# A change to a kernel

A Trainium2 kernel in raw Bass. Each change is traced through the code before it is run; then its result is given, and at the end why.

## The inputs

The reference program's inputs, by name, type and shape:

~~~text
dense_ctx: float32 [512, 16]
ids: int32 [512, 39]
tbl_0: float32 [1000, 16]
tbl_1: float32 [12500, 16]
tbl_2: float32 [1000, 16]
tbl_3: float32 [12500, 16]
tbl_4: float32 [12500, 16]
tbl_5: float32 [12500, 16]
tbl_6: float32 [125000, 16]
tbl_7: float32 [1250, 16]
tbl_8: float32 [125000, 16]
tbl_9: float32 [12500, 16]
tbl_10: float32 [1250, 16]
tbl_11: float32 [12500, 16]
tbl_12: float32 [125000, 16]
tbl_13: float32 [12500, 16]
tbl_14: float32 [1000, 16]
tbl_15: float32 [125000, 16]
tbl_16: float32 [125000, 16]
tbl_17: float32 [1000, 16]
tbl_18: float32 [1250, 16]
tbl_19: float32 [1250, 16]
tbl_20: float32 [125000, 16]
tbl_21: float32 [1000, 16]
tbl_22: float32 [125000, 16]
tbl_23: float32 [12500, 16]
tbl_24: float32 [125000, 16]
tbl_25: float32 [12500, 16]
tbl_26: float32 [1250, 16]
tbl_27: float32 [12500, 16]
tbl_28: float32 [12500, 16]
tbl_29: float32 [1000, 16]
tbl_30: float32 [1000, 16]
tbl_31: float32 [12500, 16]
tbl_32: float32 [125000, 16]
tbl_33: float32 [1000, 16]
tbl_34: float32 [1000, 16]
tbl_35: float32 [12500, 16]
tbl_36: float32 [1250, 16]
tbl_37: float32 [12500, 16]
tbl_38: float32 [125000, 16]
W_top1: float32 [272, 512]
b_top1: float32 [512]
W_top2: float32 [512, 256]
b_top2: float32 [256]
W_top3: float32 [256, 1]
L0_rec_W0: float32 [1521, 128]
L0_rec_W1: float32 [4992, 128]
~~~

## The kernel

This version passes the check below. Parts that the changes do not touch are left out, as marked.

~~~python
from contextlib import ExitStack
import concourse.bass as bass
from concourse import mybir
F32 = mybir.dt.float32
F32R = mybir.dt.float32r
BF16 = mybir.dt.bfloat16
F16 = mybir.dt.float16
I32 = mybir.dt.int32
ALU = mybir.AluOpType
ACT = mybir.ActivationFunctionType
P = 128
B, NF, D, O = 512, 39, 16, 128
CTX, H1, H2 = 16, 512, 256
TILE = 128
TILES = B // TILE
PAIRS = NF * (NF + 1) // 2
KT = -(-PAIRS // P)
REM = PAIRS - (KT - 1) * P
LEAP = 32
R = 3 * NF
COLS = 512
GROUPS = TILE * D // COLS
GB = COLS // D
BB = P // D
SUB = GB // BB
HALVES = 2
HB = BB // HALVES
HP = P // HALVES
MX = NF + 1
SELS = KT + 1
GS = TILES * GROUPS
M1, M2 = H1 // P, H2 // P
STEP = KT
BACK = STEP - 1
ROWS0 = 2 * NF
TURNED = R + BACK
EARLY = 32
CHUNKS = 4
NR = 9
NL = 2
NE = 2
CH = GS * CHUNKS
LOOK_P = 125
LOOK_T = 2
LOOK_S = 8
MID_S = 10
PARTS = 3
UNREAD = 8
def tiles_of(i):
    return (0,) if i == 0 else (2 * i - 1, 2 * i)
def right_index(c):
    return c // CHUNKS * (CHUNKS - 1) + max(c % CHUNKS - 1, 0)
def right_chunk(rc):
    return rc // (CHUNKS - 1) * CHUNKS + 1 + rc % (CHUNKS - 1)
def turns_first(q):
    return q % GROUPS == GROUPS - 1 and q < GS - 1
L2_SHARE = 6
def layer2_part(c):
    t, i = c // (GROUPS * CHUNKS) - 1, c % (GROUPS * CHUNKS) - (CHUNKS + 1)
    if t < 0 or t == TILES - 1 or i < 0:
        return None
    m0 = i * L2_SHARE
    return (t, m0, min(m0 + L2_SHARE, NF)) if m0 < NF else None
def mlp_tile(q):
    return q // GROUPS - 1 if q % GROUPS == GROUPS - 1 and q >= GROUPS else None
def turn_entries():
    tile = [[("tile", t, b) for b in range(4)] for t in range(TILES)]
    e = [[("e", q, 0)] for q in range(GS)]
    z = [[("z", q, j) for j in range(SUB)] for q in range(GS)]
    out = tile[0]
    for q in range(GS):
        out = out + (tile[q // GROUPS + 1] if turns_first(q) else []) + (z[q - 1] if q else []) + e[q]
    return out + z[GS - 1]
def field(m):
    return (m - BACK) % NF
def cin_tower(nc, A, out):
    ctx = ExitStack()
    with ctx:
        def sb(name, shape, dt=F32):
            return ctx.enter_context(nc.sbuf_tensor(name, shape, dt))
        def sem(name):
            return ctx.enter_context(nc.semaphore(name))
        def windows(ap, offset, *dims):
            return bass.AP(ap.tensor, ap.offset + offset, [ap.ap[0]] + [list(d) for d in dims])
# ... lines 85 to 87 left out
        looked = [look + mid, look]
        def in_banks(t):
            ends = [0, NL1, NL1 + NM][:len(looked) - t + 1]
            cuts = sorted(set(range(0, ends[-1], 4)) | set(ends))
            return [(n0 // 4, n0 % 4 * TILE, n0, n1) for n0, n1 in zip(cuts, cuts[1:])]
        def gathered(t, f0, f1):
            return sum(1 for f in range(f0, f1) if t >= LOOK_T or f not in looked[t])
        ident = sb("ident", [P, P])
# ... lines 96 to 105 left out
        wt1_ctx = sb("wt1_ctx", [CTX, H1])
        wt2 = sb("wt2", [P, M1, H2])
        wt3 = sb("wt3", [P, M2])
        b1 = sb("b1", [P, M1])
        b2 = sb("b2", [P, M2])
        ctx_t = sb("ctx_t", [CTX, B])
        ids = sb("ids", [P, TILES, NF], I32)
        emb = sb("emb", [P, NE, NF * D])
        ext = sb("ext", [P, D, TURNED])
        turned_room = [sb(f"turned{p}", [P, GROUPS, COLS]) for p in range(2)]
        turned = [there[0:TURNED, :, :] for there in turned_room]
        left = [sb(f"left{p}", [R, COLS]) for p in range(NL)]
        prod0 = [sb(f"prod0{p}", [ROWS0, COLS]) for p in range(2)]
        right_all = sb("right", [P, NR * 2, COLS])
        right = [right_all[:, 2 * p:2 * p + 2, :] for p in range(NR)]
        x1_sb = [sb(f"x1_sb{p}", [P, SUB, O]) for p in range(2)]
        diag = [sb(f"diag{p}", [P, SUB, HB, MX]) for p in range(2)]
        z_all = sb("z_sb", [P, 2, MX, TILE])
        z_sb = [z_all[:, p] for p in range(2)]
# ... lines 125 to 140 left out
        from_ctx = sb("from_ctx", [P, M1, B])
# ... lines 142 to 159 left out
        w0_parts = sb("w0_parts", [P, KT, 2, O], F32R)
        place_all = sb("place", [P, 3, STEP * R], F32R)
        place = [place_all[:, p, :] for p in range(3)]
        bank = [ctx.enter_context(nc.psum_tensor(f"bank{n}", [P, 512], F32)) for n in range(8)]
        ps_x = bank[0:2]
        ps_turn = bank[2:5]
        ps_mlp = bank[5]
        ps_left = bank[6:8]
        ps_place = [bank[n][0:R, :].rearrange("r (k h o) -> r k h o", k=2, o=O) for n in range(4)]
        ps_look_ids = bank[4:8]
        ps_look = bank[4:6]
        ps_mid = bank[6]
        ps_fields = bank[0]
        ps_ctx = bank[1]
        ps_last1 = [bank[n][:, 0:TILE] for n in (6, 7, 0, 1)]
        ps_last2 = bank[2:2 + M2]
        ps_last_y = bank[4]
        turn_order = turn_entries()
        def turn_bank(*entry):
            return ps_turn[turn_order.index(entry) % 3]
        def x_bank(q):
            return ps_x[q % 2]
        s_ids = sem("s_ids")
        s_look_tbl = sem("s_look_tbl")
# ... lines 184 to 197 left out
        s_look_ids_sb = sem("s_look_ids_sb")
        s_look_hot = sem("s_look_hot")
        s_look = sem("s_look")
        s_look_emb = sem("s_look_emb")
# ... lines 202 to 205 left out
        s_ctx_in = sem("s_ctx_in")
# ... lines 207 to 215 left out
        s_ones = sem("s_ones")
        s_gather_early = [sem(f"s_gather_early{t}") for t in range(TILES)]
        s_gather = [sem(f"s_gather{t}") for t in range(TILES)]
        s_ext = sem("s_ext")
        s_turn = sem("s_turn")
        s_turned_a = sem("s_turned_a")
        s_turned_d = sem("s_turned_d")
        s_left_in = [sem(f"s_left_in{p}") for p in range(NL)]
        s_right_in = [sem(f"s_right_in{p}") for p in range(NR)]
        s_left_ps = sem("s_left_ps")
        s_shift = sem("s_shift")
        s_left_first = sem("s_left_first")
        s_prod = sem("s_prod")
        s_l1 = sem("s_l1")
        s_x1 = sem("s_x1")
        s_m = sem("s_m")
        s_diag = sem("s_diag")
        s_z = sem("s_z")
        s_z_sb = sem("s_z_sb")
        s_r2 = sem("s_r2")
        s_r2_sb = sem("s_r2_sb")
        s_ctx = sem("s_ctx")
        s_from_ctx = sem("s_from_ctx")
# ... lines 239 to 244 left out
        s_y_sb = sem("s_y_sb")
# ... lines 246 to 248 left out
        def _(sp):
            sp.dma_start(ids[:, :, :], A["ids"].rearrange("(t p) f -> p t f", p=P)).then_inc(s_ids, 16)
            sp.dma_start(ident[:, :], A["ident"]).then_inc(s_ident, 16)
            sp.dma_start(sel[:, :, :], A["sel"][0:NF, :, :].bitcast(BF16)).then_inc(s_sel, 16)
            sp.dma_start(w0, A["w0"].rearrange("p k o -> p (k o)")).then_inc(s_w0, 16)
            sp.dma_start(w0_mirror, A["w0_mirror"].rearrange("p k o -> p (k o)")).then_inc(s_w0, 16)
            for n, f in enumerate(look):
                sp.dma_start(look_tbl[:, n, :, :], A[f"tbl_{f}"].rearrange("(p s) d -> p s d", s=LOOK_S)).then_inc(s_look_tbl, 16)
            for n, f in enumerate(mid):
                sp.dma_start(mid_tbl[:, n, :, :], A[f"tbl_{f}"].rearrange("(p s) d -> p s d", s=MID_S)).then_inc(s_mid_tbl, 16)
            sp.dma_start(wt1_ctx[:, :], A["wt1_ctx"]).then_inc(s_ctx_in, 16)
            sp.dma_start(ctx_t[:, :], A["ctx_t"]).then_inc(s_ctx_in, 16)
            sp.dma_start(b1[:, :], A["b1"]).then_inc(s_ctx_in, 16)
            sp.dma_start(w1[:, :, :], A["w1"]).then_inc(s_w1, 16)
            sp.dma_start(wt1[:, :, :], A["wt1"]).then_inc(s_wt, 16)
            sp.dma_start(wt2[:, :, :], A["wt2"]).then_inc(s_wt, 16)
            sp.dma_start(wt3[:, :], A["wt3"]).then_inc(s_wt, 16)
            sp.dma_start(b2[:, :], A["b2"]).then_inc(s_wt, 16)
            def load_left(q):
                t, g = divmod(q, GROUPS)
                if q > NL:
                    sp.wait_ge(s_left_ps, q - NL)
                for i in range(3):
                    sp.dma_start(left[q % NL][i * NF:(i + 1) * NF, :],
                                 turned[t % 2][BACK + STEP * i:BACK + STEP * i + NF, g, :],
                                 ).then_inc(s_left_in[q % NL], 16)
            def load_right(c):
                q, i = divmod(c, CHUNKS)
                t, g = divmod(q, GROUPS)
                rc = right_index(c)
                if rc >= NR:
                    sp.wait_ge(s_l1, right_chunk(rc - NR) + 1)
                for n, k in enumerate(tiles_of(i)):
                    sp.dma_start(right[rc % NR][0:R, n, :], turned[t % 2][k:k + R, g, :]).then_inc(s_right_in[rc % NR], 16)
            for q in range(GS):
                if q % GROUPS == 0:
                    sp.wait_ge(s_turned_a, 2 * (q // GROUPS + 1))
                    sp.wait_ge(s_turned_d, 2 * (q // GROUPS + 1))
                if q > 0:
                    load_left(q)
                for i in range(1, CHUNKS):
                    load_right(q * CHUNKS + i)
            sp.wait_ge(s_y_sb, TILES)
            sp.dma_start(out.rearrange("b o -> o b"), y_sb[:, :]).then_inc(s_out, 16)
            sp.wait_ge(s_out, 16)
        @block.gpsimd
        def _(pool):
            nc.gpsimd.iota(number_i[:, :], pattern=[[0, 1]], base=0, channel_multiplier=1).then_inc(s_look_first, 1)
            nc.gpsimd.iota(look_first[:, 0:1], pattern=[[0, 1]], base=0, channel_multiplier=LOOK_S).then_inc(s_look_first, 1)
            nc.gpsimd.iota(look_first[:, 1:2], pattern=[[0, 1]], base=0, channel_multiplier=MID_S).then_inc(s_look_first, 1)
            nc.gpsimd.iota(places_i, pattern=[[1, STEP * R]], base=0, channel_multiplier=0).then_inc(s_places, 1)
            pool.wait_ge(s_ids, 16)
            for t in range(TILES):
                if t >= NE:
                    pool.wait_ge(s_ext, 3 * (t - NE + 1))
                for f in range(NF):
                    if gathered(t, f, f + 1) == 0:
                        continue
                    nc.gpsimd.indirect_dma_start(
                        out=emb[:, t % NE, f * D:(f + 1) * D], out_offset=None, in_=A[f"tbl_{f}"],
                        in_offset=bass.IndirectOffsetOnAxis(ap=ids[:, t, f:f + 1], axis=0),
                    ).then_inc(s_gather_early[t] if f < EARLY else s_gather[t], 16)
        def take_turned(copy, t, b):
            return copy(turned[t % 2][:, :, :].rearrange("r g (j d b) -> r d (g j) b", d=D, b=HB)[:, b * 4:(b + 1) * 4, :, :],
                        turn_bank("tile", t, b)[0:TURNED, :].rearrange("r (d n b) -> r d n b", d=4, b=HB))
        @block.scalar
        def _(act):
            def extend(t, f0, f1):
                fields = emb[:, t % NE, :].rearrange("p (f d) -> p d f", d=D)
                thrice = ext[:, :, BACK:TURNED].rearrange("p d (i f) -> p i d f", i=3)
                nc.scalar.copy(thrice[:, :, :, f0:f1], fields[:, :, f0:f1].unsqueeze(1).to_broadcast([P, 3, D, f1 - f0]),
                               ).then_inc(s_ext, 1)
            def extend_early(t):
                if t:
                    act.wait_ge(s_turn, 4 * t)
                if t < LOOK_T:
                    act.wait_ge(s_look_emb, sum(len(looked[u]) for u in range(t + 1)))
                act.wait_ge(s_gather_early[t], 16 * gathered(t, 0, EARLY))
                extend(t, 0, EARLY)
            def extend_late(t):
                act.wait_ge(s_gather[t], 16 * gathered(t, EARLY, NF))
                extend(t, EARLY, NF)
                nc.scalar.copy(ext[:, :, 0:BACK], emb[:, t % NE, :].rearrange("p (f d) -> p d f", d=D)[:, :, NF - BACK:NF],
                               ).then_inc(s_ext, 1)
            def take_turned_a(t):
                for b in (0, 2):
                    act.wait_ge(s_turn, 4 * t + b + 1)
                    take_turned(nc.scalar.copy, t, b).then_inc(s_turned_a, 1)
            def take_left(q):
                act.wait_ge(s_left_in[q % NL], 48 * ((q + 1) // NL))
                if q >= 2:
                    act.wait_ge(s_prod, (q - 1) * CHUNKS)
                nc.scalar.copy(ps_left[q % 2][0:R, :], left[q % NL][0:R, :]).then_inc(s_left_ps, 1)
            def take_x1(q):
                act.wait_ge(s_l1, (q + 1) * CHUNKS)
                nc.scalar.copy(x1_sb[q % 2][:, :, :],
                               x_bank(q)[:, :].rearrange("p (j o) -> p j o", j=SUB)).then_inc(s_x1, 1)
            def take_z(q, j):
                act.wait_ge(s_z, q * SUB + j + 1)
                t, g = divmod(q, GROUPS)
                n, h = divmod(j, HALVES)
                b0 = g * GB + n * 2 * BB
                nc.scalar.copy(z_sb[t % 2][:, :, b0:b0 + 2 * BB].rearrange("n m (i h b) -> n h i b m", i=2, h=HALVES)[:, h],
                               turn_bank("z", q, j)[:, 0:BB * MX].rearrange("n (i b m) -> n i b m", i=2, m=MX)).then_inc(s_z_sb, 1)
            def take_r2(t):
                act.wait_ge(s_r2, t + 1)
                nc.scalar.copy(r2_sb[:, :], ps_mlp[:, 0:TILE]).then_inc(s_r2_sb, 1)
            def take_h1(t):
                act.wait_ge(s_h1_sum, t + 1)
                nc.scalar.activation(h1_sb[:, :, :], h1_sum[:, :, :], ACT.Relu).then_inc(s_h1_sb, 1)
            def take_h2(t):
                act.wait_ge(s_h2, t + 1)
                for m in range(M2):
                    last = nc.scalar.activation(h2_sb[:, m, :], ps_mlp[:, m * TILE:(m + 1) * TILE], ACT.Relu,
                                                bias=b2[:, m:m + 1])
                last.then_inc(s_h2_sb, 1)
            def take_y(t):
                act.wait_ge(s_y, t + 1)
                nc.scalar.copy(y_sb[:, t * TILE:(t + 1) * TILE], ps_mlp[0:1, 0:TILE]).then_inc(s_y_sb, 1)
# ... lines 368 to 386 left out
            act.wait_ge(s_mid_tbl, 16 * NM)
            nc.scalar.copy(mid_parts[:, :, :, 0, :], mid_tbl[:, :, :, :]).then_inc(s_mid_part, 1)
            act.wait_ge(s_mid_rest, 1)
            nc.scalar.copy(mid_parts[:, :, :, 1, :], mid_tbl[:, :, :, :]).then_inc(s_mid_part, 1)
            act.wait_ge(s_placed, KT)
            for n, ps in enumerate(ps_place):
                k0, k1 = 2 * n, min(2 * n + 2, KT)
                nc.scalar.copy(wr[:, k0:k1, :], ps[:, 0:k1 - k0, 0, :]).then_inc(s_wr_a, 1)
            extend_early(0)
            extend_late(0)
            take_turned_a(0)
            act.wait_ge(s_ctx_in, 16 * 3)
            act.wait_ge(s_wt, 16 * 4)
            for q in range(GS):
                for i in range(CHUNKS):
                    c = q * CHUNKS + i
                    before = layer2_part(c - 1) if c else None
                    if before and before[2] == NF:
                        take_r2(before[0])
                    if i == 0 and turns_first(q):
                        extend_late(q // GROUPS + 1)
                    if q > 0 and i == 0:
                        take_x1(q - 1)
                    if i == 0 and turns_first(q):
                        take_turned_a(q // GROUPS + 1)
                    if q > 0 and mlp_tile(q - 1) is not None and i == 0:
                        take_h2(mlp_tile(q - 1))
                    if q == 0:
                        act.wait_ge(s_ctx, i + 1)
                        nc.scalar.activation(from_ctx[:, i, :], ps_ctx[:, :], ACT.Identity,
                                             bias=b1[:, i:i + 1]).then_inc(s_from_ctx, 1)
                    if i == 1 and q < GS - 1:
                        take_left(q + 1)
                    if q > 0 and 1 <= i < 3:
                        take_z(q - 1, 2 * i - 2)
                        take_z(q - 1, 2 * i - 1)
                    if q > 0 and mlp_tile(q - 1) is not None and i == 2:
                        take_y(mlp_tile(q - 1))
                    if mlp_tile(q) is not None and i == 2:
                        take_h1(mlp_tile(q))
                    if i == CHUNKS - 1 and turns_first(q + 1):
                        extend_early((q + 1) // GROUPS + 1)
            take_x1(GS - 1)
            take_h2(TILES - 2)
            take_y(TILES - 2)
            for j in range(SUB):
                take_z(GS - 1, j)
            take_r2(TILES - 1)
            for m in range(M1):
                act.wait_ge(s_h1, TILES - 1 + m + 1)
                nc.scalar.activation(h1_sb[:, m, :], ps_last1[m], ACT.Relu, bias=b1[:, m:m + 1]).then_inc(s_h1_sb, 1)
            for m in range(M2):
                act.wait_ge(s_h2, TILES - 1 + m + 1)
                nc.scalar.activation(h2_sb[:, m, :], ps_last2[m][:, 0:TILE], ACT.Relu,
                                     bias=b2[:, m:m + 1]).then_inc(s_h2_sb, 1)
# ... lines 442 to 444 left out
        def _(dve):
            def take_turned_d(t):
                for b in (1, 3):
                    dve.wait_ge(s_turn, 4 * t + b + 1)
                    take_turned(nc.vector.tensor_copy, t, b).then_inc(s_turned_d, 1)
            def multiply(c):
                if c >= CH:
                    return
                q, i = divmod(c, CHUNKS)
                t, g = divmod(q, GROUPS)
                if i == 0:
                    if q:
                        dve.wait_ge(s_left_ps, q)
                    else:
                        dve.wait_ge(s_left_first, 1)
                    if q >= 2:
                        dve.wait_ge(s_l1, (q - 2) * CHUNKS + 1)
                    nc.vector.tensor_tensor(prod0[q % 2][:, :], turned[t % 2][0:ROWS0, g, :], ps_left[q % 2][0:ROWS0, :],
                                            ALU.mult).then_inc(s_prod, 1)
                    return
                rc = right_index(c)
                dve.wait_ge(s_right_in[rc % NR], 32 * (rc // NR + 1))
                nc.vector.tensor_tensor(right[rc % NR][0:R], right[rc % NR][0:R],
                                        ps_left[q % 2][0:R, :].unsqueeze(1).to_broadcast([R, 2, COLS]),
                                        ALU.mult).then_inc(s_prod, 1)
            def spread(q, j):
                if j == 0:
                    dve.wait_ge(s_m, q + 1)
                if q >= 2:
                    dve.wait_ge(s_z, (q - 2) * SUB + j // 2 * 2 + 2)
                e_m = turn_bank("e", q, 0)[:, j * NF:(j + 1) * NF].unsqueeze(1)
                nc.vector.tensor_tensor(diag[q % 2][:, j, :, 0:NF], e_m.to_broadcast([P, HB, NF]),
                                        own[:, :].unsqueeze(2).to_broadcast([P, HB, NF]),
                                        ALU.mult).then_inc(s_diag, 1)
            def add_ctx(t):
                dve.wait_ge(s_h1, t + 1)
                dve.wait_ge(s_from_ctx, M1)
                nc.vector.tensor_tensor(h1_sum[:, :, :], ps_mlp[:, :].rearrange("p (m b) -> p m b", m=M1),
                                        from_ctx[:, :, t * TILE:(t + 1) * TILE], ALU.add).then_inc(s_h1_sum, 1)
# ... lines 484 to 486 left out
                def step(last, n):
                    last.then_inc(s_where, 1)
                    dve.wait_ge(s_where, n)
# ... lines 490 to 510 left out
            def meet(k2):
                r = P if k2 < KT - 1 else REM
                if k2 >= 3:
                    dve.wait_ge(s_placed, k2 - 2)
                nc.vector.tensor_scalar(place[k2 % 3][0:r, :], places[0:r, :], where[11][0:r, k2:k2 + 1], None,
                                        ALU.is_equal).then_inc(s_place, 1)
            def compare(t, n):
                nc.vector.tensor_scalar(look_hot[:, n, :, :], look_ids[t][:, :, :], float(n), look_first_f[:, 0:1],
                                        ALU.subtract, ALU.is_equal).then_inc(s_look_hot, 1)
            def compare_mid(n):
                nc.vector.tensor_scalar(mid_hot[:, n, :, :], mid_ids[:, :, :], float(n), look_first_f[:, 1:2],
                                        ALU.subtract, ALU.is_equal).then_inc(s_mid_hot, 1)
            def add_parts(t, ps, fields):
                for n, f in enumerate(fields):
                    nc.vector.tensor_reduce(emb[:, t, f * D:(f + 1) * D],
                                            ps[:, n * PARTS * D:(n + 1) * PARTS * D].rearrange("b (a d) -> b d a", d=D),
                                            mybir.AxisListType.X, ALU.add).then_inc(s_look_emb, 1)
            def take_look(t):
                dve.wait_ge(s_look, t + 1)
                add_parts(t, ps_look[t], look)
# ... lines 531 to 585 left out
            add_parts(0, ps_mid, mid)
            for k2 in range(4, KT):
                meet(k2)
            dve.wait_ge(s_placed, KT)
            for n, ps in enumerate(ps_place):
                k0, k1 = 2 * n, min(2 * n + 2, KT)
                dve.wait_ge(s_wr_a, n + 1)
                nc.vector.tensor_tensor(wr[:, k0:k1, :], wr[:, k0:k1, :], ps[:, 0:k1 - k0, 1, :], ALU.add).then_inc(s_wr_d, 1)
            dve.wait_ge(s_look_ids_sb, len(in_banks(0)) + len(in_banks(1)))
            for n in range(LOOK_S):
                compare(1, n)
            take_turned_d(0)
            for c in range(3):
                multiply(c)
            for q in range(GS):
                for i in range(CHUNKS):
                    c = q * CHUNKS + i
                    if q > 0 and i == 0:
                        for j in range(SUB):
                            spread(q - 1, j)
                    if i == 0 and turns_first(q):
                        take_turned_d(q // GROUPS + 1)
                    if i == 2 and mlp_tile(q) is not None:
                        add_ctx(mlp_tile(q))
                    multiply(c + 3)
                    if q == 1 and i == 3:
                        take_look(1)
            for j in range(SUB):
                spread(GS - 1, j)
        @block.tensor
        def _(pe):
            def take_turn(*entry):
                e = turn_order.index(entry)
                if e >= 3:
                    kind, n, j = turn_order[e - 3]
                    if kind == "tile":
                        pe.wait_ge(s_turned_d if j % 2 else s_turned_a, 2 * n + j // 2 + 1)
                    elif kind == "e":
                        pe.wait_ge(s_diag, (n + 1) * SUB)
                    else:
                        pe.wait_ge(s_z_sb, n * SUB + j + 1)
                return turn_bank(*entry)
            def turn_tile(t):
                for b in range(4):
                    ps = take_turn("tile", t, b)
                    if b == 0:
                        pe.wait_ge(s_ext, 3 * (t + 1))
                    for d in range(4):
                        last = nc.tensor.transpose(ps[0:TURNED, d * TILE:(d + 1) * TILE], ext[:, b * 4 + d, :], ident[:, :])
                    last.then_inc(s_turn, 1)
            def layer1(c):
                q, i = divmod(c, CHUNKS)
                x = x_bank(q)
                r = R if i else ROWS0
                if i == 0 and q == 1:
                    pe.wait_ge(s_from_ctx, M1)
                if i == 0 and q >= 2:
                    pe.wait_ge(s_x1, q - 1)
                pe.wait_ge(s_prod, c + 1)
                for n, k in enumerate(tiles_of(i)):
                    prod = right[right_index(c) % NR][0:r, n, :] if i else prod0[q % 2][:, :]
                    for j in range(SUB):
                        last = nc.tensor.matmul(x[:, j * O:(j + 1) * O], prod[:, j * P:(j + 1) * P], wr[0:r, k, :],
                                                start=(k == 0 and j == 0), stop=(k == KT - 1 and j == SUB - 1))
                last.then_inc(s_l1, 1)
            def turn_e(q):
                t, g = divmod(q, GROUPS)
                ps = take_turn("e", q, 0)
                for j in range(SUB):
                    last = nc.tensor.transpose(ps[:, j * NF:(j + 1) * NF], turned[t % 2][0:NF, g, j * P:(j + 1) * P],
                                               ident[0:NF, 0:NF])
                last.then_inc(s_m, 1)
            def interact(q, n):
                if n == 0:
                    pe.wait_ge(s_x1, q + 1)
                z = [take_turn("z", q, 2 * n + h) for h in range(HALVES)]
                for i in range(2):
                    j = 2 * n + i
                    pe.wait_ge(s_diag, q * SUB + j + 1)
                    for h in range(HALVES):
                        rows = slice(h * HP, (h + 1) * HP)
                        last = nc.tensor.matmul(z[h][:, i * HB * MX:(i + 1) * HB * MX], x1_sb[q % 2][rows, j, :],
                                                diag[q % 2][rows, j, :, :].rearrange("p b m -> p (b m)"), start=True, stop=True)
                        if i == 1:
                            last.then_inc(s_z, 1)
            def layer2(t, m0, m1):
                if m0 == 0:
                    pe.wait_ge(s_z_sb, (t + 1) * (GROUPS * SUB))
                    if t:
                        pe.wait_ge(s_y_sb, t)
                for m in range(m0, m1):
                    last = nc.tensor.matmul(ps_mlp[:, 0:TILE], w1[:, field(m), :], z_sb[t % 2][:, m, :],
                                            start=(m == 0), stop=(m == NF - 1))
                if m1 == NF:
                    last.then_inc(s_r2, 1)
            def hidden1(t):
                pe.wait_ge(s_r2_sb, t + 1)
                for m in range(M1):
                    o, w = ps_mlp[:, m * TILE:(m + 1) * TILE], slice(m * P, (m + 1) * P)
                    nc.tensor.matmul(o, wt1[:, 0, w], z_sb[t % 2][:, NF, :], start=True, stop=False)
                    last = nc.tensor.matmul(o, wt1[:, 1, w], r2_sb[:, :], start=False, stop=True)
                last.then_inc(s_h1, 1)
            def hidden2(t):
                pe.wait_ge(s_h1_sb, t + 1)
                for m in range(M2):
                    for c in range(M1):
                        last = nc.tensor.matmul(ps_mlp[:, m * TILE:(m + 1) * TILE], wt2[:, c, m * P:(m + 1) * P],
                                                h1_sb[:, c, :], start=(c == 0), stop=(c == M1 - 1))
                last.then_inc(s_h2, 1)
            def output(t):
                pe.wait_ge(s_h2_sb, t + 1)
                for c in range(M2):
                    last = nc.tensor.matmul(ps_mlp[0:1, 0:TILE], wt3[:, c:c + 1], h2_sb[:, c, :],
                                            start=(c == 0), stop=(c == M2 - 1))
                last.then_inc(s_y, 1)
            def broadcast_ids(t):
                for n, f in enumerate(looked[t]):
                    nc.tensor.matmul(ps_look_ids[n // 4][0:LOOK_P, n % 4 * TILE:(n % 4 + 1) * TILE],
                                     ids_f[:, t, f:f + 1].to_broadcast([P, LOOK_P]), ident[:, :],
                                     start=True, stop=True).then_inc(s_look_ids, 1)
            def look_up(t):
                pe.wait_ge(s_look_part, 2)
                pe.wait_ge(s_look_rest, 2)
                for i in range(LOOK_S):
                    pe.wait_ge(s_look_hot, t * LOOK_S + i + 1)
                    for n in range(NL1):
                        last = nc.tensor.matmul(ps_look[t][:, n * PARTS * D:(n + 1) * PARTS * D], look_hot[:, i, n, :],
                                                look_parts[:, n, i, :, :].rearrange("p a d -> p (a d)"),
                                                start=(i == 0 and n == 0), stop=(i == LOOK_S - 1 and n == NL1 - 1))
                last.then_inc(s_look, 1)
            def look_up_mid():
                pe.wait_ge(s_mid_part, 2)
                pe.wait_ge(s_mid_rest, 2)
                pe.wait_ge(s_mid_hot, MID_S)
                for i in range(MID_S):
                    for n in range(NM):
                        last = nc.tensor.matmul(ps_mid[:, n * PARTS * D:(n + 1) * PARTS * D], mid_hot[:, i, n, :],
                                                mid_parts[:, n, i, :, :].rearrange("p a d -> p (a d)"),
                                                start=(i == 0 and n == 0), stop=(i == MID_S - 1 and n == NM - 1))
                last.then_inc(s_mid, 1)
            def place_weights(k2):
                r = P if k2 < KT - 1 else REM
                pe.wait_ge(s_place, k2 + 1)
                for k in range(KT):
                    last = nc.tensor.matmul(ps_place[k // 2][:, k % 2].rearrange("r h o -> r (h o)"),
                                            place[k2 % 3][0:r, k * R:(k + 1) * R],
                                            w0_parts[0:r, k2, :, :].rearrange("p h o -> p (h o)"),
                                            start=(k2 == 0 and k % 2 == 0),
                                            stop=(k2 == KT - 1 and (k % 2 == 1 or k == KT - 1)))
                last.then_inc(s_placed, 1)
# ... lines 736 to 751 left out
            look_up_mid()
            for k2 in range(2, KT):
                place_weights(k2)
            look_up(1)
            pe.wait_ge(s_wr_a, len(ps_place))
            pe.wait_ge(s_wr_d, len(ps_place))
            pe.wait_ge(s_ext, 1)
            for n in range(UNREAD):
                nc.tensor.matmul(ps_ctx[:, :], w0_parts[:, 0, 0, :], w0_parts[:, 0:2, :, :].rearrange("p k h o -> p (k h o)"),
                                 start=True, stop=True)
            pe.wait_ge(s_ident, 16)
            pe.wait_ge(s_ones, 2)
            turn_tile(0)
            pe.wait_ge(s_shift, 3)
            pe.wait_ge(s_turned_a, 2)
            pe.wait_ge(s_turned_d, 2)
            nc.tensor.matmul(ps_left[0][0:R, :], shift[:, :], turned[0][0:NF, 0, :], start=True, stop=True).then_inc(s_left_first, 1)
            pe.wait_ge(s_ctx_in, 16 * 3)
            pe.wait_ge(s_w1, 16)
            pe.wait_ge(s_wt, 16 * 4)
            for q in range(GS):
                for i in range(CHUNKS):
                    c = q * CHUNKS + i
                    layer1(c)
                    if i == 0 and turns_first(q):
                        turn_tile(q // GROUPS + 1)
                    if q == 0:
                        if i:
                            pe.wait_ge(s_from_ctx, i)
                        nc.tensor.matmul(ps_ctx[:, :], wt1_ctx[:, i * P:(i + 1) * P], ctx_t[:, :],
                                         start=True, stop=True).then_inc(s_ctx, 1)
                    if q > 0 and 1 <= i < 3:
                        interact(q - 1, i - 1)
                    if i == 3:
# ... lines 786 to 821 left out
_TABLES = [f"tbl_{f}" for f in range(NF)]
def _places():
    return ([[(row, k)] for k in range(KT - 1) for row in range(P)]
            + [[(row + LEAP * place, KT - 1) for place in range(3)] for row in range(REM)])
def _left(row):
    low = 3 * LEAP
    return row % LEAP if row < low else LEAP + (row - low) % (NF - LEAP)
_PAIRS = [(m, n) for n in range(NF) for m in range(n + 1)]
def _first_order():
    return {place: pair for pair, places in zip(_PAIRS, _places()) for place in places}
# ... lines 832 to 859 left out
    orders = {"w0": _shared_order(), "w0f": _first_order()}
# ... lines 861 to 900 left out
def kernel(**inputs):
    import concourse.bacc as _bacc
    from concourse.bass_utils import run_bass_kernel_spmd as _run
    nc = _bacc.Bacc("TRN2", target_bir_lowering=False, num_devices=1)
    arrays, args = {}, {}
    for name, a in _laid_out(inputs).items():
        arrays[f"in_{name}"] = a
        args[name] = nc.dram_tensor(f"in_{name}", a.shape, mybir.dt.from_np(a.dtype), kind="ExternalInput").ap()
    y = nc.dram_tensor("out_y", (B, 1), F32, kind="ExternalOutput").ap()
    cin_tower(nc, args, y)
    return _run(nc, [arrays], core_ids=[0]).results[0]["out_y"]
~~~

## The check

Each version is built for the chip and then run in the instruction-level simulator with its race detector on. The run must end, and the outputs must be finite and agree with the reference within bounds. A version can fail by a data race, a semaphore race, a deadlock, NaN or inf, wrong values, a read of memory that it has not written, or a refusal by the build. The simulator fills memory that was never written with NaN and refuses most reads of bytes that still belong to an earlier tile.

## Change 1, to the kernel above

~~~diff
--- before.py
+++ after.py
@@ -34,7 +34,8 @@
 BACK = STEP - 1
 ROWS0 = 2 * NF
 TURNED = R + BACK
-EARLY = 32
+EARLY = NF - BACK
+EXT = 5
 CHUNKS = 4
 NR = 9
 NL = 2
@@ -45,7 +46,7 @@
 LOOK_S = 8
 MID_S = 10
 PARTS = 3
-UNREAD = 8
+UNREAD = 5
 def tiles_of(i):
     return (0,) if i == 0 else (2 * i - 1, 2 * i)
 def right_index(c):
@@ -54,6 +55,8 @@
     return rc // (CHUNKS - 1) * CHUNKS + 1 + rc % (CHUNKS - 1)
 def turns_first(q):
     return q % GROUPS == GROUPS - 1 and q < GS - 1
+def turn_chunk(q):
+    return 0 if q < GROUPS else 1
 L2_SHARE = 6
 def layer2_part(c):
     t, i = c // (GROUPS * CHUNKS) - 1, c % (GROUPS * CHUNKS) - (CHUNKS + 1)
@@ -170,13 +173,23 @@
         ps_look = bank[4:6]
         ps_mid = bank[6]
         ps_fields = bank[0]
-        ps_ctx = bank[1]
+        ps_ctx = [bank[5], bank[7], bank[1], bank[7]]
+        ps_unread = bank[0]
+        ps_right_first = [bank[5], bank[4]]
         ps_last1 = [bank[n][:, 0:TILE] for n in (6, 7, 0, 1)]
         ps_last2 = bank[2:2 + M2]
         ps_last_y = bank[4]
         turn_order = turn_entries()
         def turn_bank(*entry):
             return ps_turn[turn_order.index(entry) % 3]
+        def z_bank(q, j):
+            return ps_mlp if (q, j) == (GS - 1, SUB - 1) else turn_bank("z", q, j)
+        def z_copy(copy, q, j):
+            t, g = divmod(q, GROUPS)
+            n, h = divmod(j, HALVES)
+            b0 = g * GB + n * 2 * BB
+            return copy(z_sb[t % 2][:, :, b0:b0 + 2 * BB].rearrange("n m (i h b) -> n h i b m", i=2, h=HALVES)[:, h],
+                        z_bank(q, j)[:, 0:BB * MX].rearrange("n (i b m) -> n i b m", i=2, m=MX))
         def x_bank(q):
             return ps_x[q % 2]
         s_ids = sem("s_ids")
@@ -216,6 +229,7 @@
         s_ones = sem("s_ones")
         s_gather_early = [sem(f"s_gather_early{t}") for t in range(TILES)]
         s_gather = [sem(f"s_gather{t}") for t in range(TILES)]
+        s_gather_last = [sem(f"s_gather_last{t}") for t in range(TILES)]
         s_ext = sem("s_ext")
         s_turn = sem("s_turn")
         s_turned_a = sem("s_turned_a")
@@ -225,6 +239,8 @@
         s_left_ps = sem("s_left_ps")
         s_shift = sem("s_shift")
         s_left_first = sem("s_left_first")
+        s_right_first = sem("s_right_first")
+        s_left_first_sb = sem("s_left_first_sb")
         s_prod = sem("s_prod")
         s_l1 = sem("s_l1")
         s_x1 = sem("s_x1")
@@ -232,6 +248,7 @@
         s_diag = sem("s_diag")
         s_z = sem("s_z")
         s_z_sb = sem("s_z_sb")
+        s_z_last = sem("s_z_last")
         s_r2 = sem("s_r2")
         s_r2_sb = sem("s_r2_sb")
         s_ctx = sem("s_ctx")
@@ -266,6 +283,8 @@
             sp.dma_start(b2[:, :], A["b2"]).then_inc(s_wt, 16)
             def load_left(q):
                 t, g = divmod(q, GROUPS)
+                if q == NL:
+                    sp.wait_ge(s_prod, 2)
                 if q > NL:
                     sp.wait_ge(s_left_ps, q - NL)
                 for i in range(3):
@@ -287,7 +306,8 @@
                 if q > 0:
                     load_left(q)
                 for i in range(1, CHUNKS):
-                    load_right(q * CHUNKS + i)
+                    if (q, i) != (0, 1):
+                        load_right(q * CHUNKS + i)
             sp.wait_ge(s_y_sb, TILES)
             sp.dma_start(out.rearrange("b o -> o b"), y_sb[:, :]).then_inc(s_out, 16)
             sp.wait_ge(s_out, 16)
@@ -300,36 +320,37 @@
             pool.wait_ge(s_ids, 16)
             for t in range(TILES):
                 if t >= NE:
-                    pool.wait_ge(s_ext, 3 * (t - NE + 1))
+                    pool.wait_ge(s_ext, EXT * (t - NE + 1))
                 for f in range(NF):
                     if gathered(t, f, f + 1) == 0:
                         continue
                     nc.gpsimd.indirect_dma_start(
                         out=emb[:, t % NE, f * D:(f + 1) * D], out_offset=None, in_=A[f"tbl_{f}"],
                         in_offset=bass.IndirectOffsetOnAxis(ap=ids[:, t, f:f + 1], axis=0),
-                    ).then_inc(s_gather_early[t] if f < EARLY else s_gather[t], 16)
+                    ).then_inc(s_gather_early[t] if f < EARLY else s_gather[t] if f < NF - 1 else s_gather_last[t], 16)
         def take_turned(copy, t, b):
             return copy(turned[t % 2][:, :, :].rearrange("r g (j d b) -> r d (g j) b", d=D, b=HB)[:, b * 4:(b + 1) * 4, :, :],
                         turn_bank("tile", t, b)[0:TURNED, :].rearrange("r (d n b) -> r d n b", d=4, b=HB))
         @block.scalar
         def _(act):
-            def extend(t, f0, f1):
+            def extend_early(t, i):
+                if i == 0:
+                    if t:
+                        act.wait_ge(s_turn, 4 * t)
+                    if t < LOOK_T:
+                        act.wait_ge(s_look_emb, sum(len(looked[u]) for u in range(t + 1)))
+                    act.wait_ge(s_gather_early[t], 16 * gathered(t, 0, EARLY))
                 fields = emb[:, t % NE, :].rearrange("p (f d) -> p d f", d=D)
-                thrice = ext[:, :, BACK:TURNED].rearrange("p d (i f) -> p i d f", i=3)
-                nc.scalar.copy(thrice[:, :, :, f0:f1], fields[:, :, f0:f1].unsqueeze(1).to_broadcast([P, 3, D, f1 - f0]),
-                               ).then_inc(s_ext, 1)
-            def extend_early(t):
-                if t:
-                    act.wait_ge(s_turn, 4 * t)
-                if t < LOOK_T:
-                    act.wait_ge(s_look_emb, sum(len(looked[u]) for u in range(t + 1)))
-                act.wait_ge(s_gather_early[t], 16 * gathered(t, 0, EARLY))
-                extend(t, 0, EARLY)
-            def extend_late(t):
-                act.wait_ge(s_gather[t], 16 * gathered(t, EARLY, NF))
-                extend(t, EARLY, NF)
-                nc.scalar.copy(ext[:, :, 0:BACK], emb[:, t % NE, :].rearrange("p (f d) -> p d f", d=D)[:, :, NF - BACK:NF],
-                               ).then_inc(s_ext, 1)
+                nc.scalar.copy(ext[:, :, BACK + i * NF:BACK + i * NF + EARLY], fields[:, :, 0:EARLY]).then_inc(s_ext, 1)
+            def extend_late(t, f0, f1):
+                fields = emb[:, t % NE, :].rearrange("p (f d) -> p d f", d=D)
+                nc.scalar.copy(windows(ext[:, :, :], f0 - EARLY, (NF, 4), (TURNED, D), (1, f1 - f0)),
+                               fields[:, :, f0:f1].unsqueeze(1).to_broadcast([P, 4, D, f1 - f0])).then_inc(s_ext, 1)
+            def extend_rest(t):
+                act.wait_ge(s_gather[t], 16 * gathered(t, EARLY, NF - 1))
+                extend_late(t, EARLY, NF - 1)
+                act.wait_ge(s_gather_last[t], 16)
+                extend_late(t, NF - 1, NF)
             def take_turned_a(t):
                 for b in (0, 2):
                     act.wait_ge(s_turn, 4 * t + b + 1)
@@ -345,11 +366,11 @@
                                x_bank(q)[:, :].rearrange("p (j o) -> p j o", j=SUB)).then_inc(s_x1, 1)
             def take_z(q, j):
                 act.wait_ge(s_z, q * SUB + j + 1)
-                t, g = divmod(q, GROUPS)
-                n, h = divmod(j, HALVES)
-                b0 = g * GB + n * 2 * BB
-                nc.scalar.copy(z_sb[t % 2][:, :, b0:b0 + 2 * BB].rearrange("n m (i h b) -> n h i b m", i=2, h=HALVES)[:, h],
-                               turn_bank("z", q, j)[:, 0:BB * MX].rearrange("n (i b m) -> n i b m", i=2, m=MX)).then_inc(s_z_sb, 1)
+                z_copy(nc.scalar.copy, q, j).then_inc(s_z_sb, 1)
+            def take_ctx(m):
+                act.wait_ge(s_ctx, m + 1)
+                nc.scalar.activation(from_ctx[:, m, :], ps_ctx[m][:, :], ACT.Identity,
+                                     bias=b1[:, m:m + 1]).then_inc(s_from_ctx, 1)
             def take_r2(t):
                 act.wait_ge(s_r2, t + 1)
                 nc.scalar.copy(r2_sb[:, :], ps_mlp[:, 0:TILE]).then_inc(s_r2_sb, 1)
@@ -392,10 +413,17 @@
             for n, ps in enumerate(ps_place):
                 k0, k1 = 2 * n, min(2 * n + 2, KT)
                 nc.scalar.copy(wr[:, k0:k1, :], ps[:, 0:k1 - k0, 0, :]).then_inc(s_wr_a, 1)
-            extend_early(0)
-            extend_late(0)
+            act.wait_ge(s_ctx_in, 16 * 3)
+            take_ctx(0)
+            take_ctx(1)
+            for i in range(3):
+                extend_early(0, i)
+            extend_rest(0)
             take_turned_a(0)
-            act.wait_ge(s_ctx_in, 16 * 3)
+            act.wait_ge(s_left_first, 1)
+            nc.scalar.copy(left[0][0:R, :], ps_left[0][0:R, :]).then_inc(s_left_first_sb, 1)
+            take_ctx(2)
+            take_ctx(3)
             act.wait_ge(s_wt, 16 * 4)
             for q in range(GS):
                 for i in range(CHUNKS):
@@ -403,33 +431,35 @@
                     before = layer2_part(c - 1) if c else None
                     if before and before[2] == NF:
                         take_r2(before[0])
-                    if i == 0 and turns_first(q):
-                        extend_late(q // GROUPS + 1)
                     if q > 0 and i == 0:
                         take_x1(q - 1)
-                    if i == 0 and turns_first(q):
+                    if turns_first(q) and i == turn_chunk(q):
                         take_turned_a(q // GROUPS + 1)
                     if q > 0 and mlp_tile(q - 1) is not None and i == 0:
                         take_h2(mlp_tile(q - 1))
-                    if q == 0:
-                        act.wait_ge(s_ctx, i + 1)
-                        nc.scalar.activation(from_ctx[:, i, :], ps_ctx[:, :], ACT.Identity,
-                                             bias=b1[:, i:i + 1]).then_inc(s_from_ctx, 1)
-                    if i == 1 and q < GS - 1:
+                    if i == 1 and q < GS - 1 and not turns_first(q):
                         take_left(q + 1)
+                    if turns_first(q + 1) and q >= GROUPS and 1 <= i < 3:
+                        extend_early((q + 1) // GROUPS + 1, i - 1)
                     if q > 0 and 1 <= i < 3:
                         take_z(q - 1, 2 * i - 2)
                         take_z(q - 1, 2 * i - 1)
+                    if turns_first(q + 1) and q < GROUPS and i == 2:
+                        extend_early(1, 0)
+                        extend_early(1, 1)
+                    if i == turn_chunk(q) + 1 and turns_first(q):
+                        take_left(q + 1)
                     if q > 0 and mlp_tile(q - 1) is not None and i == 2:
                         take_y(mlp_tile(q - 1))
                     if mlp_tile(q) is not None and i == 2:
                         take_h1(mlp_tile(q))
                     if i == CHUNKS - 1 and turns_first(q + 1):
-                        extend_early((q + 1) // GROUPS + 1)
+                        extend_early((q + 1) // GROUPS + 1, 2)
+                        extend_rest((q + 1) // GROUPS + 1)
             take_x1(GS - 1)
             take_h2(TILES - 2)
             take_y(TILES - 2)
-            for j in range(SUB):
+            for j in (0, 2):
                 take_z(GS - 1, j)
             take_r2(TILES - 1)
             for m in range(M1):
@@ -463,7 +493,15 @@
                                             ALU.mult).then_inc(s_prod, 1)
                     return
                 rc = right_index(c)
-                dve.wait_ge(s_right_in[rc % NR], 32 * (rc // NR + 1))
+                if rc == 0:
+                    dve.wait_ge(s_left_first_sb, 1)
+                    for n in range(2):
+                        dve.wait_ge(s_right_first, n + 1)
+                        last = nc.vector.tensor_tensor(right[0][0:R, n, :], ps_right_first[n][0:R, :], left[0][0:R, :],
+                                                       ALU.mult)
+                    last.then_inc(s_prod, 1)
+                    return
+                dve.wait_ge(s_right_in[rc % NR], 32 * (rc // NR + (1 if rc % NR else 0)))
                 nc.vector.tensor_tensor(right[rc % NR][0:R], right[rc % NR][0:R],
                                         ps_left[q % 2][0:R, :].unsqueeze(1).to_broadcast([R, 2, COLS]),
                                         ALU.mult).then_inc(s_prod, 1)
@@ -586,13 +624,15 @@
             add_parts(0, ps_mid, mid)
             for k2 in range(4, KT):
                 meet(k2)
+            dve.wait_ge(s_look_ids_sb, len(in_banks(0)) + len(in_banks(1)))
+            for n in range(LOOK_S // 2):
+                compare(1, n)
             dve.wait_ge(s_placed, KT)
             for n, ps in enumerate(ps_place):
                 k0, k1 = 2 * n, min(2 * n + 2, KT)
                 dve.wait_ge(s_wr_a, n + 1)
                 nc.vector.tensor_tensor(wr[:, k0:k1, :], wr[:, k0:k1, :], ps[:, 0:k1 - k0, 1, :], ALU.add).then_inc(s_wr_d, 1)
-            dve.wait_ge(s_look_ids_sb, len(in_banks(0)) + len(in_banks(1)))
-            for n in range(LOOK_S):
+            for n in range(LOOK_S // 2, LOOK_S):
                 compare(1, n)
             take_turned_d(0)
             for c in range(3):
@@ -603,20 +643,28 @@
                     if q > 0 and i == 0:
                         for j in range(SUB):
                             spread(q - 1, j)
-                    if i == 0 and turns_first(q):
+                    if turns_first(q) and i == turn_chunk(q):
                         take_turned_d(q // GROUPS + 1)
                     if i == 2 and mlp_tile(q) is not None:
                         add_ctx(mlp_tile(q))
-                    multiply(c + 3)
+                    if turns_first(q) and turn_chunk(q) == 1 and i in (1, 2):
+                        if i == 2:
+                            multiply(c + 2)
+                            multiply(c + 3)
+                    else:
+                        multiply(c + 3)
                     if q == 1 and i == 3:
                         take_look(1)
             for j in range(SUB):
                 spread(GS - 1, j)
+            for j in (1, 3):
+                dve.wait_ge(s_z, (GS - 1) * SUB + j + 1)
+                z_copy(nc.vector.tensor_copy, GS - 1, j).then_inc(s_z_last, 1)
         @block.tensor
         def _(pe):
             def take_turn(*entry):
                 e = turn_order.index(entry)
-                if e >= 3:
+                if e >= 3 and entry != ("z", GS - 1, SUB - 1):
                     kind, n, j = turn_order[e - 3]
                     if kind == "tile":
                         pe.wait_ge(s_turned_d if j % 2 else s_turned_a, 2 * n + j // 2 + 1)
@@ -624,12 +672,12 @@
                         pe.wait_ge(s_diag, (n + 1) * SUB)
                     else:
                         pe.wait_ge(s_z_sb, n * SUB + j + 1)
-                return turn_bank(*entry)
+                return z_bank(*entry[1:]) if entry[0] == "z" else turn_bank(*entry)
             def turn_tile(t):
                 for b in range(4):
                     ps = take_turn("tile", t, b)
                     if b == 0:
-                        pe.wait_ge(s_ext, 3 * (t + 1))
+                        pe.wait_ge(s_ext, EXT * (t + 1))
                     for d in range(4):
                         last = nc.tensor.transpose(ps[0:TURNED, d * TILE:(d + 1) * TILE], ext[:, b * 4 + d, :], ident[:, :])
                     last.then_inc(s_turn, 1)
@@ -659,6 +707,8 @@
                 if n == 0:
                     pe.wait_ge(s_x1, q + 1)
                 z = [take_turn("z", q, 2 * n + h) for h in range(HALVES)]
+                if (q, n) == (GS - 1, 1):
+                    pe.wait_ge(s_y_sb, TILES - 1)
                 for i in range(2):
                     j = 2 * n + i
                     pe.wait_ge(s_diag, q * SUB + j + 1)
@@ -670,7 +720,11 @@
                             last.then_inc(s_z, 1)
             def layer2(t, m0, m1):
                 if m0 == 0:
-                    pe.wait_ge(s_z_sb, (t + 1) * (GROUPS * SUB))
+                    if t < TILES - 1:
+                        pe.wait_ge(s_z_sb, (t + 1) * (GROUPS * SUB))
+                    else:
+                        pe.wait_ge(s_z_sb, TILES * GROUPS * SUB - 2)
+                        pe.wait_ge(s_z_last, 2)
                     if t:
                         pe.wait_ge(s_y_sb, t)
                 for m in range(m0, m1):
@@ -723,6 +777,9 @@
                                                 mid_parts[:, n, i, :, :].rearrange("p a d -> p (a d)"),
                                                 start=(i == 0 and n == 0), stop=(i == MID_S - 1 and n == NM - 1))
                 last.then_inc(s_mid, 1)
+            def part_of_ctx(m):
+                nc.tensor.matmul(ps_ctx[m][:, :], wt1_ctx[:, m * P:(m + 1) * P], ctx_t[:, :],
+                                 start=True, stop=True).then_inc(s_ctx, 1)
             def place_weights(k2):
                 r = P if k2 < KT - 1 else REM
                 pe.wait_ge(s_place, k2 + 1)
@@ -752,12 +809,18 @@
             look_up_mid()
             for k2 in range(2, KT):
                 place_weights(k2)
-            look_up(1)
+            pe.wait_ge(s_ctx_in, 16 * 3)
+            part_of_ctx(0)
+            part_of_ctx(1)
             pe.wait_ge(s_wr_a, len(ps_place))
             pe.wait_ge(s_wr_d, len(ps_place))
+            part_of_ctx(2)
+            look_up(1)
+            pe.wait_ge(s_from_ctx, 2)
+            part_of_ctx(3)
             pe.wait_ge(s_ext, 1)
             for n in range(UNREAD):
-                nc.tensor.matmul(ps_ctx[:, :], w0_parts[:, 0, 0, :], w0_parts[:, 0:2, :, :].rearrange("p k h o -> p (k h o)"),
+                nc.tensor.matmul(ps_unread[:, :], w0_parts[:, 0, 0, :], w0_parts[:, 0:2, :, :].rearrange("p k h o -> p (k h o)"),
                                  start=True, stop=True)
             pe.wait_ge(s_ident, 16)
             pe.wait_ge(s_ones, 2)
@@ -766,20 +829,17 @@
             pe.wait_ge(s_turned_a, 2)
             pe.wait_ge(s_turned_d, 2)
             nc.tensor.matmul(ps_left[0][0:R, :], shift[:, :], turned[0][0:NF, 0, :], start=True, stop=True).then_inc(s_left_first, 1)
-            pe.wait_ge(s_ctx_in, 16 * 3)
+            for n, k in enumerate(tiles_of(1)):
+                nc.tensor.matmul(ps_right_first[n][0:R, :], ident[0:TURNED, k:k + R], turned[0][0:TURNED, 0, :],
+                                 start=True, stop=True).then_inc(s_right_first, 1)
             pe.wait_ge(s_w1, 16)
             pe.wait_ge(s_wt, 16 * 4)
             for q in range(GS):
                 for i in range(CHUNKS):
                     c = q * CHUNKS + i
                     layer1(c)
-                    if i == 0 and turns_first(q):
+                    if turns_first(q) and i == turn_chunk(q):
                         turn_tile(q // GROUPS + 1)
-                    if q == 0:
-                        if i:
-                            pe.wait_ge(s_from_ctx, i)
-                        nc.tensor.matmul(ps_ctx[:, :], wt1_ctx[:, i * P:(i + 1) * P], ctx_t[:, :],
-                                         start=True, stop=True).then_inc(s_ctx, 1)
                     if q > 0 and 1 <= i < 3:
                         interact(q - 1, i - 1)
                     if i == 3:
~~~

### Trace

1. The diff in order.
 - Constants: `EARLY` becomes 39-6=33, `EXT = 5`, `UNREAD` 5, and `turn_chunk` is 0 for q=3, 1 for q=7 and 11.
 - PSUM names: `ps_ctx = [bank[5], bank[7], bank[1], bank[7]]`, `ps_unread = bank[0]`, `ps_right_first = [bank[5], bank[4]]`; `z_bank` sends (15,3) to bank 5; `z_copy` is factored out.
 - New semaphores: `s_gather_last`, `s_right_first`, `s_left_first_sb`, `s_z_last`.
 - SP: `load_left(2)` waits `s_prod` 2; `load_right(1)` is skipped.
 - Pool: `EXT` in the `s_ext` wait; field 38 gets its own semaphore.
 - ACT: `ext` filled by three early and two late copies; `take_ctx` 0 and 1 after the `wr` copies, 2 and 3 after `left[0]` is filled; turn work moved.
 - DVE: four `compare(1, n)` moved up; chunk 1's product comes from PSUM; two last z copies.
 - PE: context matmuls moved before and after `look_up(1)`, new `ps_right_first` matmuls, changed final waits.

2. `ext` coverage, TURNED=123. Early copies write columns 6..38, 45..77, 84..116. Late windows start at f0-33 with step 39, count 4: columns 0..5, 39..44, 78..83, 117..122. Together all 123 columns. Field 33 lands at 39, which is also BACK+33. Five increments per tile match `EXT * (t + 1)` on PE and the Pool wait for buffer reuse.

3. Does `s_gather_last[t]` reach 16? It does for t=2, 3, where everything is gathered. For t=0, 1 it needs field 38 outside `looked[t]`; the lines defining `look` and `mid` are left out, so this remains open and is not used.

4. Moved compares: `compare(1, 0..3)` overwrite `look_hot` slots. Could `look_up(0)` still read them? DVE has passed `meet(6)`, which waits `s_placed` 4, thus `place_weights(3)`. The printed PE part has only `look_up(1)` after that point, so any `look_up(0)` in the omitted lines comes earlier, and PE matmuls complete in program order. Closed.

5. Chunk 1 and `right[0]`: rc=0 is loaded by no DMA, so `s_right_in[0]` first gets 32 from rc=9. The wait there is 32*(1+0)=32; rc=18 waits 64. For rc=10 it is 32*(1+1)=64, after two loads. Consistent. `left[0]` is written by ACT, read by DVE in `multiply(1)`, and `load_left(2)` waits `s_prod` 2; `take_left(2)` waits 48*(3//2)=48, one load of three. Consistent.

6. q=7 order: DVE i=0 issues `multiply(31)`; i=1 waits `s_turn` for tile 2. PE reaches `turn_tile(2)` after `layer1(29)`, needing `s_prod` 30, already issued. `multiply(32)` comes at i=2, when `take_left(8)` on ACT follows `take_z(6, 3)`, whose matmuls follow `layer1(30)`. No cycle. At q=3, `multiply(16)` at i=1 needs `take_left(4)` after `take_z(2, 1)`, fed by `interact(2, 0)` after `layer1(13)`. No cycle.

7. Bank 5 and 7 before `part_of_ctx(0)` and `(1)`: could the id copies out of these banks still be unread? Pool cannot touch PSUM, so such copies are on ACT or DVE. None is in ACT's printed part from the `mid_parts` copies on, nor in DVE's printed part from `add_parts(0, ps_mid, mid)` on. PE has passed `s_mid_part` 2 and `s_place` 7, both later on these FIFO engines. Closed.

8. Bank 5 after `part_of_ctx(0)`. PE order is `part_of_ctx(0)`, `part_of_ctx(1)`, waits `s_wr_a` 4 and `s_wr_d` 4, `part_of_ctx(2)`, `look_up(1)`, and only then `pe.wait_ge(s_from_ctx, 2)`. `look_up(1)` writes `ps_look[1]`, and `ps_look = bank[4:6]`, so it writes bank 5. The reader of the context in bank 5 is ACT's `take_ctx(0)`, counted in `s_from_ctx`. Does any other wait cover this reader?
 - `s_wr_a` 4 is incremented by the last `wr` copy, which stands before `take_ctx(0)` on ACT. It does not cover it.
 - `s_wr_d` 4 is DVE's last add, depending only on `s_wr_a` and `s_placed`.
 - `s_look_hot` up to 16 comes from DVE compares, after waits on `s_wr_a` and the ids, none on `s_from_ctx`.
 - `s_look_part` and `s_look_rest`: any ACT increment stands in the part before the `wr` copies, and the printed Pool code has no wait on `s_from_ctx`; DVE's only printed wait on it is in `add_ctx`, later.
 So the PE write of bank 5 in `look_up(1)` and the ACT read of 512 columns of bank 5 are unordered. Step i=0 needs `s_look_hot` 9, raised before DVE's weight adds, so the write can start as soon as `part_of_ctx(2)` is through, while ACT has just begun the 512-column activation. The Trainium skill's PSUM page says that a TensorE write with a ScalarE read on one bank and quadrant at once is a collision with wrong data; a synchronisation per bank is demanded.

9. Bank 5 once more: `look_up(1)` leaves tile 1's sums there, and `take_look(1)` reads them only at q=1, i=3. Meanwhile PE issues `ps_right_first[0]` into bank 5, rows 0..116, with `start=True`, before the main loop. Nothing on PE waits for `s_look_emb`. DVE then reduces right-operand values into `emb[:, 1, ...]` for the looked fields. That is finite and wrong on every schedule, though it shows only when outputs are compared, or by a later check.

10. Other banks. `ps_ctx[2]` on bank 1 follows both `wr` waits and `layer1` at q=1 still waits `s_from_ctx` 4. Bank 7's second context follows `s_from_ctx` 2, and `take_left(1)` follows `take_ctx(3)` on ACT. Bank 4's `ps_right_first[1]` follows `s_turned_a` 2, and its next user z(0,0) comes after `layer1(1)`, needing `s_prod` 2. All closed. The last z in bank 5 follows `s_y_sb` 3; `layer2(3)` waits `s_z_sb` 62 and `s_z_last` 2: 60+2 ACT copies and two DVE copies. Closed.

11. Ranking. Two faults sit on bank 5. The unordered pair `look_up(1)` against `take_ctx(0)` holds in the semaphore graph on any schedule and is met during the prologue. The overwritten look-up sums give wrong values later. The forecast is a data race first, with wrong values as the alternative if the race is not flagged.

Verdict before the run: it fails with a data race (chance of passing: 3 in 100).

### Result

The version failed with a data race.

~~~text
PsumBankConflict: PSUM bank conflict (core 0): PE WRITE(bank5) and the earlier Activation READ(bank5) both use PSUM bank 5, partitions 0-31, and nothing orders them: the earlier instruction is Activation instruction #25 and engine PE is only synchronized with Activation instructions through #24.
Prior Instruction I-732 : ACT Activation wait:S[s_ctx]>=1 out=[dt.float32@from_ctx_set:[[2048, 128], [1, 512]]] in=[dt.float32@bank5_set:[[512, 128], [1, 512]], dt.float32@b1_set:[[4, 128], [1, 1]], 1, 0] func=ActivationFunctionType.Identity  update:S[s_from_ctx]++1
Current Instruction I-1752 :  PE Matmult wait:S[s_look_hot]>=9 out=[dt.float32@bank5_set:[[512, 128], [1, 48]]] in=[dt.bfloat16@z_sb_set+12544:[[20480, 125], [1, 48]], dt.bfloat16@z_sb_set:[[20480, 125], [1, 128]]] start_tensor_calc=True stop_tensor_calc=False tile_size=(128, 128) tile_position=(0, 0) 
~~~

## Trying a fix

Step 8: Activation #25 (I-732) is `take_ctx(0)`, PE's I-1752 is `look_up(1)` at hot count 9, on bank 5. Context 0 needs another bank: bank 6, idle until after `s_from_ctx` 2. Step 9's overwrite needs bank 2; ACT and DVE reads of `ps_left[0]` need an order.

~~~diff
--- before.py
+++ after.py
@@ -174,7 +174,7 @@
         ps_mid = bank[6]
         ps_fields = bank[0]
-        ps_ctx = [bank[5], bank[7], bank[1], bank[7]]
+        ps_ctx = [bank[6], bank[7], bank[1], bank[7]]
         ps_unread = bank[0]
-        ps_right_first = [bank[5], bank[4]]
+        ps_right_first = [bank[2], bank[4]]
         ps_last1 = [bank[n][:, 0:TILE] for n in (6, 7, 0, 1)]
         ps_last2 = bank[2:2 + M2]
@@ -487,5 +487,5 @@
                         dve.wait_ge(s_left_ps, q)
                     else:
-                        dve.wait_ge(s_left_first, 1)
+                        dve.wait_ge(s_left_first_sb, 1)
                     if q >= 2:
                         dve.wait_ge(s_l1, (q - 2) * CHUNKS + 1)
~~~

`place_weights(6)` waits `s_place` 7, after DVE's `ps_mid` reads, so bank 6 is free. Bank 2 is free after both turned waits; z(0,1) reuses it only after `layer1(5)`, past `multiply(1)`. `multiply(0)` now waits for ACT's copy, which needs nothing from it, so no cycle arises. Tile 1's sums survive until `take_look(1)`. The remaining risks are step 3's open count for field 38 and left-out aliases of `from_ctx` or `left`; passing is more likely than not. Chance of passing: 80 in 100.

The patched version failed with a data race.

~~~text
RaceCondition: Single-core race (core 0)
WRITE(bank7) without proper synchronization with prior op READ(bank7) which is Activation instruction #36, but this WRITE is only synchronized with Activation instructions through #33.
Prior Instruction I-753 : ACT Activation wait:S[s_ctx]>=4 out=[dt.float32@from_ctx_set+1536:[[2048, 128], [1, 512]]] in=[dt.float32@bank7_set:[[512, 128], [1, 512]], dt.float32@b1_set+3:[[4, 128], [1, 1]], 1, 0] func=ActivationFunctionType.Identity  update:S[s_from_ctx]++1
Current Instruction I-756 : ACT TensorCopy wait:S[s_left_in1]>=48 out=[dt.float32@bank7_set:[[512, 117], [1, 512]]] in=[dt.float32@left1_set:[[512, 117], [1, 512]]]  update:S[s_left_ps]++1
~~~

### A second try, on top of the first

The first try's faults are gone; its patch fell short of another one that the first had hidden. Activation #36 (I-753) is `take_ctx(3)`: it waits `s_ctx` 4 and reads bank 7. I-756 is `take_left(1)`, which waits only `s_left_in[1]` 48 and writes 117 partitions of bank 7. For q = 1 the `s_prod` wait is skipped, so ACT has acquired its own work only through #33; program order on ACT is no completion. The change's `ps_ctx` list set this off by putting context 3 into `ps_left[1]`'s bank; trace step 10 relied on ACT order alone. The repair must wait for the fourth `s_from_ctx` before that write. `take_left(2)` on bank 6 is covered: `s_prod` 4 follows DVE's wait for the `left[0]` copy, and PE took `s_from_ctx` 2 before that bank's matmul.

~~~diff
--- before.py
+++ after.py
@@ -358,4 +358,6 @@
             def take_left(q):
                 act.wait_ge(s_left_in[q % NL], 48 * ((q + 1) // NL))
+                if q == 1:
+                    act.wait_ge(s_from_ctx, M1)
                 if q >= 2:
                     act.wait_ge(s_prod, (q - 1) * CHUNKS)
~~~

`take_ctx(3)` stands before `take_left(1)` on ACT and raises `s_from_ctx` to 4, its final value, so the wait orders the bank 7 read before the write and cannot deadlock. No increment follows it. The later `take_left` calls keep their `s_prod` waits. What is left is the unrun main loop with its moved turn work, the field 38 count of tile 1 and the final DVE z copies; their printed counts agree. Chance of passing: 83 in 100.

The patched version passed the check.

The pass confirms that the two bank edits, the changed wait in `multiply(0)` and the added wait in `take_left(1)` work together; none was tested alone, and the patched version was not run on a chip. The patch cures the faults. It gives up the overlap of `multiply(0)` with ACT's copy of `ps_left[0]`, itself a collision of reads, and leaves the `s_left_first_sb` wait in `multiply(1)` redundant. "The first try's faults are gone" says too much: that run showed only the bank 5 message gone.

## Why change 1 failed

The deciding rule is in the Trainium skill's page "PSUM — Partial Sum Buffer": two engines on one bank and quadrant must be ordered. By that page a chip is exposed too. If the two overlap, it raises `PSUM_COLLISION` and the reader mostly gets wrong data; if ACT is late, the matmul could overwrite unread context. Before the change, `look_up(1)` wrote the same bank, but the context used `bank[1]` and ran later.

The second fault has a rule of its own: outside PE's matmuls and transposes, the check takes an engine's earlier read as finished only where a wait or an explicit drain covers it, even for a write by that same engine. Before the change, `take_left(1)` wrote a bank that held no context. The message gives the check's view; no run shows that a chip would meet this second fault.

The trace in hindsight. The forecast was right. Step 8 decided it, naming both instructions of the message. Its "depending only on `s_wr_a` and `s_placed`" is inexact: DVE's adds also stand behind the moved `s_look_ids_sb` wait, which does not order `take_ctx(0)`.

Step 9's second fault is sound by the code, and no run showed it by itself. The patched version puts `ps_right_first` in banks 2 and 4.

Step 10 closed bank 7 because `take_left(1)` follows `take_ctx(3)` on ACT; the first try's run refuted that.

Missed by steps 5 and 10: after `s_left_first` 1, ACT copies `ps_left[0]` to `left[0]` while DVE's `multiply(0)` reads the same bank 6, unordered. The skill counts read against read as a collision; the patched version orders the two. Step 3 rested on left-out lines; the patched version keeps those waits and passes, which settles it for the simulator.

To carry over. When a change moves results into other PSUM banks or issues their matmuls earlier, list every user of each bank in program order. Check that waits order any two accesses by different engines to the same bank and quadrant, reads against reads included, and that no write comes before the last read of what the bank holds. For this check, a write by a later instruction of the engine that read the bytes also needs a wait or an explicit drain that covers that read.
